# A change to a kernel

A Trainium2 kernel in raw Bass. Each change is traced through the code before it is run; then its result is given, and at the end why.

## The inputs

From the reference program:

~~~python
kernel_name = 'mk_gnn_ffn_d1_gnn_r32_d85fd0'
~~~

The reference program's inputs, by name, type and shape:

~~~text
x: float32 [625, 512]
src: int32 [10625]
dst: int32 [10625]
edge_type_8: int32 [10625]
L0_gnn_W_self: float32 [512, 512]
L0_gnn_b_self: float32 [512]
L0_gnn_W_rel: float32 [16, 512, 512]
L0_gnn_b_rel: float32 [16, 512]
L0_ffn_router_w: float32 [16, 512]
L0_ffn_gate_w: float32 [16, 512, 1024]
L0_ffn_up_w: float32 [16, 512, 1024]
L0_ffn_down_w: float32 [16, 1024, 512]
~~~

## The kernel

This version passes the check below. Parts that the changes do not touch are left out, as marked.

~~~python
from contextlib import ExitStack
import concourse.bass as bass
from concourse import mybir
F32 = mybir.dt.float32
F32R = mybir.dt.float32r
F16 = mybir.dt.float16
I32 = mybir.dt.int32
U32 = mybir.dt.uint32
ALU = mybir.AluOpType
ACT = mybir.ActivationFunctionType
AX = mybir.AxisListType
P = 128
N, D = 625, 512
TP, T = 125, 5
KC = D // P
R = 8
E = 10625
EP, EC = 125, 85
WIN = 18
NW = 36
# ... lines 21 to 29 left out
NX, F = 16, 1024
SLOTS = T * P
FC = F // P
MAXOV = (2 * N - NX) // P
TILES = NX + MAXOV
# ... lines 35 to 41 stand in the diff
    with ctx:
        def sb(name, shape, dt, c=ctx):
            return c.enter_context(nc.sbuf_tensor(name, shape, dt))
        def ps(name, shape, dt, c):
            return c.enter_context(nc.psum_tensor(name, shape, dt))
        def sem(name):
            return ctx.enter_context(nc.semaphore(name))
# ... lines 49 to 51 left out
        ident = sb("ident", [P, P], F32)
        ident16 = sb("ident16", [P, P], F16)
        ones = sb("ones", [P, P], F32)
        x_sb = sb("x_sb", [TP, T, D], F32)
        agg_whole = sb("agg_whole", [P, T, D], F32)
        agg_sb = agg_whole[0:TP]
# ... lines 58 to 61 left out
        before = sb("before", [TP, TP], F16)
        ones16 = sb("ones16", [TP, TP], F16)
        slot_iota = sb("slot_iota", [TP, P], F16)
# ... lines 65 to 84 stand in the diff
        t_full, wt_hi, wt_lo = sem("t_full"), sem("wt_hi"), sem("wt_lo")
        a_ready, at_ready = sem("a_ready"), sem("at_ready")
        h_full, h_hi, h_lo = sem("h_full"), sem("h_hi"), sem("h_lo")
# ... lines 88 to 97 stand in the diff
        slots_full, slots_ready, list_ready = sem("slots_full"), sem("slots_ready"), sem("list_ready")
        loaded = {k: [sem(f"{k}{i}_loaded") for i in range(2)] for k in "gud"}
# ... lines 100 to 117 left out
        def normalize(dve, xs, xn, nth, prepare=None):
            v = nc.vector
            for t in range(T + 1):
                if t < T:
                    if prepare:
                        link("dve", dve, prepare(t))
                    link("dve", dve, v.bn_stats(stats[:, t], xs[:, t]))
                    link("dve", dve, v.bn_aggr(meanvar[:, t], stats[:, t]))
                    v.tensor_scalar(rstd[:, t:t + 1], meanvar[:, t, 1:2], LN_EPS, None, ALU.add).then_inc(var_ready, 1)
                if t > 0:
                    dve.wait_ge(root_ready, T * nth + t)
                    link("dve", dve, v.reciprocal(rstd[:, t - 1:t], rstd[:, t - 1:t]))
                    v.tensor_scalar(xn[:, t - 1], xs[:, t - 1], meanvar[:, t - 1, 0:1], rstd[:, t - 1:t],
                                    ALU.subtract, ALU.mult).then_inc(ln_ready, 1)
        def root(act, nth, t):
            act.wait_ge(var_ready, T * nth + t + 1)
            nc.scalar.activation(rstd[:, t:t + 1], rstd[:, t:t + 1], ACT.Sqrt).then_inc(root_ready, 1)
        with ExitStack() as g:
# ... lines 136 to 151 stand in the diff
                e_src = sb("e_src", [EP, EC], I32, f)
                e_dst = sb("e_dst", [EP, EC + 1], I32, f)
                e_type = sb("e_type", [EP, EC], I32, f)
# ... lines 155 to 161 left out
                win_f = sb("win_f", [EP, NW + 1], F32, f)
                counts = sb("counts", [EP, NW + 2], F32, f)
                crow = sb("crow", [1, NW + 2], F32, f)
# ... lines 165 to 174 stand in the diff
                    return p_t[:, t, 0:KC * TP].rearrange("p (c n) -> p c n", c=KC)
# ... lines 176 to 192 stand in the diff
                                 e_pack[:].rearrange("p c k -> p (c k)")).then_inc(edges_stored, 16)
# ... lines 194 to 196 left out
                    sp.dma_start(y_dram[NX * P:TILES * P, :].rearrange("(c p) d -> p c d", p=P),
                                 zero_rows[:].unsqueeze(1).to_broadcast([P, MAXOV, D])).then_inc(later_cleared, 16)
                    for i in range(2):
                        sp.dma_start(stage_gate[:, 2 * i:2 * i + 2], gate_w[0].rearrange("(c p) f -> p c f", p=P)[:, 2 * i:2 * i + 2]
                                     ).then_inc(loaded["g"][i], 16)
# ... lines 202 to 208 stand in the diff
                    nc.gpsimd.iota(iota_i[:], [[1, PAIRS * KEYS]], base=0, channel_multiplier=0).then_inc(consts_ready, 1)
                    nc.gpsimd.memset(ones[:], 1.0).then_inc(consts_ready, 1)
                    pool.wait_ge(consts_ready, 3)
                    nc.gpsimd.affine_select(out=ident[:], in_=ones[:], compare_op=ALU.is_equal, fill=0.0, base=0,
# ... lines 213 to 220 stand in the diff
                    nc.gpsimd.iota(token_id_i[:], [[TP, T]], base=0, channel_multiplier=1)
                    link("pool", pool, nc.gpsimd.iota(expert_iota_i[:], [[1, NX]], base=0, channel_multiplier=0))
                    nc.gpsimd.tensor_copy(token_id[:], token_id_i[:])
                    nc.gpsimd.tensor_copy(expert_iota[:], expert_iota_i[:])
# ... lines 225 to 230 stand in the diff
                    dve.wait_ge(edge_loaded, 64)
                    dve.wait_ge(consts_ready, 2)
                    link("dve", dve, v.tensor_scalar(e_winf[:], e_dst[:, 0:EC], (WIN - 1) / 2, 1 / WIN, ALU.subtract, ALU.mult))
# ... lines 234 to 241 left out
                    v.tensor_copy(win_f[:], iota_i[0:EP, 0:NW + 1])
                    v.tensor_reduce(counts[:, NW + 1:NW + 2], below[:, 0, :], AX.X, ALU.add)
                    v.scalar_tensor_tensor(e_pack[:, :, 1], e_pair[:], -float(PAIR), e_src[:], ALU.mult, ALU.add)
# ... lines 245 to 255 stand in the diff
                    link("dve", dve, v.tensor_reduce(flags[:, 0:1], cdiff[:], AX.X, ALU.max))
                    link("dve", dve, v.tensor_scalar(flags[:, 1:2], flags[:, 0:1], float(CAP), None, ALU.is_gt))
                    link("dve", dve, v.tensor_tensor(flags[:, 2:3], flags[:, 1:2], crow[:, NW + 1:NW + 2], ALU.add))
# ... lines 259 to 289 stand in the diff
                src_hot = sb("src_hot", [P, 2, CH, PAIR], F16, f)
# ... lines 291 to 295 left out
                degree_t = sb("degree_t", [2 * R, N], F32, f)
                zero_row = sb("zero_row", [1, D], F32R, f)
# ... lines 298 to 304 stand in the diff
                    with nc.Block() as block:
# ... lines 306 to 336 stand in the diff
                            v.memset(zero_row[:].bitcast(F32), 0.0).then_inc(zero_ready, 1)
                            def window(q, k):
                                dve.wait_ge(win_loaded[k], 16 * q + 16)
                                if not (isinstance(q, int) and q == 0 and k < 2):
                                    dve.wait_ge(a_full, 4 * q + k - 1)
                                for c in range(CH):
                                    v.tensor_scalar(key_hot[:, k % 2, c], iota_row[:], win_key[:, bass.ds(4 * q + k, 1)],
                                                    win_edges[:, k, c, 0:1], ALU.add, ALU.is_equal)
# ... lines 345 to 371 stand in the diff
                            v.tensor_scalar(offs[:, 0:NW], offs[:, 0:NW], float(CAP), None, ALU.add)
                            def steps(r, last):
                                for n in range(2 * T):
# ... lines 375 to 383 stand in the diff
                            dve.wait_ge(deg_full, 1)
                            v.tensor_copy(degree_t[:, 0:4 * TP], p_tr[0:2 * R, 0:4 * TP])
                            v.tensor_copy(degree_t[:, 4 * TP:N], p_h[0:2 * R, 0, 0:TP]).then_inc(deg_copied, 1)
# ... lines 387 to 399 stand in the diff
                            def a_direct(r, st):
                                s.activation(lhs_a[:, st], a16[:, st, r, 0:N] if isinstance(r, int) else a16[:, st, bass.ds(r, 1), 0:N].rearrange("p a n -> p (a n)"),
                                             ACT.Copy, accum_out=degree[:, st, bass.ds(r, 1)]).then_inc(a_ready, 1)
                            def a_turned(r, dt, full):
                                act.wait_ge(t_full, full)
                                s.activation(lhs_at[:, dt].rearrange("p (t n) -> p t n", t=T), p_tr16[:, :, 0:TP], ACT.Copy,
                                             accum_out=degree[:, dt, bass.ds(r + R, 1)]).then_inc(at_ready, 1)
                            def store_counts(q, k):
                                act.wait_ge(a_full, 4 * q + k + 1)
                                for x in range(2):
                                    tiles = (T + 1 - x) // 2
                                    i = s.copy(a16[:, x::2, :, bass.ds((4 * q + k) * WIN, WIN)],
# ... lines 412 to 426 stand in the diff
                                    store_counts(q, k)
                            act.wait_ge(a_stored, NW)
# ... lines 429 to 449 stand in the diff
                            steps(R - 1, True)
# ... lines 451 to 460 stand in the diff
                                                    a16[:, st, bass.ds(r, 1), dt * TP:(dt + 1) * TP].rearrange("p a n -> p (a n)"),
                                                    ident16[0:TP, 0:TP])
                                i.then_inc(t_full, 1)
                            def split_product(o, slot, t, dc, start, stop):
                                at = slice(t * TP, (t + 1) * TP)
                                m.matmul(o, xt_hi[:, dc, at], wt_hi_sb[:, slot, dc], start=start, stop=False)
                                m.matmul(o, xt_hi[:, dc, at], wt_lo_sb[:, slot, dc], start=False, stop=False)
                                return m.matmul(o, xt_lo[:, dc, at], wt_hi_sb[:, slot, dc], start=False, stop=stop)
# ... lines 469 to 478 left out
                            def window(q, k):
                                pe.wait_ge(onehot_ready, 4 * q + k + 1)
                                if not (isinstance(q, int) and q == 0 and k < 2):
                                    pe.wait_ge(a_stored, 4 * q + k - 1)
                                for x in range(2):
                                    wide = (T + 1 - x) // 2 * KEYS
                                    for c in range(CH):
# ... lines 486 to 512 stand in the diff
                                    window(q, k)
                            pe.wait_ge(a_stored, NW)
                            pe.wait_ge(zero_ready, 1)
                            for t in range(T):
                                m.matmul(p_agg[0:TP, t], zero_row[:, 0:TP], zero_row[:], start=True, stop=False)
                            def steps(r, last):
# ... lines 519 to 542 stand in the diff
                                    else:
# ... lines 544 to 553 stand in the diff
                            steps(R - 1, True)
                            pe.wait_ge(at_ready, R * T)
                            pe.wait_ge(a_ready, R * T)
                            for t in range(T):
                                o = p_tr[0:2 * R, t * TP:(t + 1) * TP] if t < 4 else p_h[0:2 * R, 0, 0:TP]
                                i = m.transpose(o, degree[:, t], ident[0:TP, 0:TP])
# ... lines 560 to 566 stand in the diff
        with ExitStack() as g:
# ... lines 568 to 581 left out
            hs_lo = sb("hs_lo", [P, FC, P], F32R, g)
# ... lines 583 to 589 stand in the diff
            hot = sb("hot", [TP, 2, T, NX], F32, g)
# ... lines 591 to 618 left out
            def w_piece(k, e, i):
                w = w_dram[k][e] if isinstance(e, int) else w_dram[k][bass.ds(e, 1)].rearrange("a r f -> (a r) f")
                rows = w.shape[0] // 2
# ... lines 622 to 631 left out
            with ExitStack() as f:
                p_gate = ps("p_gate", [P, F], F32, f)
                p_up = ps("p_up", [P, F], F32, f)
                p_ht = ps("p_ht", [P, F], F32, f)
# ... lines 636 to 642 stand in the diff
                block = f.enter_context(nc.Block())
                @block.sync
                def _(sp):
# ... lines 646 to 697 left out
                    last = listed(n - 1)
                    for i in range(2):
                        sp.wait_ge(split_lo["g"], 2 * n - 1 + i)
                        sp.dma_start(as_down(half(stage["g"], "g", i)), w_piece("d", last, i)).then_inc(loaded["g"][i], 16)
                @block.gpsimd
                def _(pool):
                    q = nc.gpsimd
                    def gather(e, at):
                        q.tensor_copy(column[:], slot_token[:, bass.ds(at, 1)]).then_inc(column_copied, 1)
# ... lines 707 to 721 left out
                def _(dve):
# ... lines 723 to 730 stand in the diff
                        dve.wait_ge(split_hi[k], 2 * e + i + 1)
                        v.tensor_tensor(half(w_lo[k][:], k, i), staged(k, e, i), half(w_hi[k][:], k, i).bitcast(F32),
                                        ALU.subtract).then_inc(split_lo[k], 1)
                    def x_low(e):
                        dve.wait_ge(xt_hi_ready, e + 1)
                        v.tensor_tensor(xs_lo[:].rearrange("p c n -> p (c n)"), p_x[:], xs_hi[:].rearrange("p c n -> p (c n)").bitcast(F32),
                                        ALU.subtract).then_inc(xt_lo_ready, 1)
                    def hidden(e):
                        dve.wait_ge(done["u"], e + 1)
                        for i in range(2):
                            dve.wait_ge(silu_ready, 2 * e + i + 1)
                            v.tensor_tensor(hid[:, i * 512:(i + 1) * 512], silu[:, i * 512:(i + 1) * 512], p_up[:, i * 512:(i + 1) * 512],
                                            ALU.mult).then_inc(hid_ready, 1)
                    def h_low(e):
                        for i in range(2):
                            dve.wait_ge(ht_hi_ready, 2 * e + i + 1)
                            v.tensor_tensor(hs_lo[:, 4 * i:4 * i + 4].rearrange("p c n -> p (c n)"), p_ht[:, i * 512:(i + 1) * 512],
                                            hs_hi[:, 4 * i:4 * i + 4].rearrange("p c n -> p (c n)").bitcast(F32),
                                            ALU.subtract).then_inc(ht_lo_ready, 1)
# ... lines 750 to 765 left out
                    v.tensor_tensor(mask[:, 0:T], hot[:, 0], hot[:, 1], ALU.add).then_inc(mask_ready, 1)
                    v.tensor_tensor(gap[:], best[:, 1], best[:, 0], ALU.subtract).then_inc(gap_ready, 1)
# ... lines 768 to 821 left out
                    v.tensor_scalar(later_tiles[:], end[0:1, GROUPS - 1:GROUPS], float(NX), None, ALU.subtract).then_inc(list_ready, 1)
# ... lines 823 to 873 left out
                def _(act):
                    s = nc.scalar
                    def high(k, e, i, past=False):
# ... lines 877 to 882 left out
                        s.copy(half(w_hi[k][:], k, i), staged(k, e, i)).then_inc(split_hi[k], 1)
                    def x_high(e):
                        act.wait_ge(xt_full, e + 1)
                        s.copy(xs_hi[:].rearrange("p c n -> p (c n)"), p_x[:]).then_inc(xt_hi_ready, 1)
# ... lines 887 to 892 left out
                    def h_high(e):
                        for i in range(2):
                            act.wait_ge(ht_full, 2 * e + i + 1)
                            s.copy(hs_hi[:, 4 * i:4 * i + 4].rearrange("p c n -> p (c n)"), p_ht[:, i * 512:(i + 1) * 512]).then_inc(ht_hi_ready, 1)
                    def y_copy(e, first):
# ... lines 898 to 900 left out
                        s.copy(y_sb[:], p_y[:]).then_inc(y_copied, 1)
                        act.wait_ge(y_copied, e + 1)
                        act.dma_start(y_dram[bass.ds(e * P, P), :], y_sb[:]).then_inc(y_stored, 16)
                    def x2_copy(t):
                        act.wait_ge(x2_full, t + 1)
                        s.copy(xt2[:, t % 2].rearrange("p c n -> p (c n)"), p_t[t % 2]).then_inc(x2_copied, 1)
# ... lines 907 to 920 left out
                    s.copy(slot_token[:], p_slots).then_inc(slots_ready, 1)
# ... lines 922 to 961 left out
                    act.sem_inc(all_stored, 1)
# ... lines 963 to 972 stand in the diff
                            i = m.matmul(p_logits[:, t], xt2[:, t % 2, dc], router_t[:, dc], start=(dc == 0), stop=(dc == KC - 1))
# ... lines 974 to 1012 left out
                    def down(e, first, last=False):
                        key, at = ("g", e + 1) if last else ("d", e)
                        hi, lo = [as_down(w[key][:]) for w in (w_hi, w_lo)]
                        if not first:
                            pe.wait_ge(y_copied, e)
                        for c in range(FC):
                            if c % 4 == 0:
                                pe.wait_ge(ht_lo_ready, 2 * e + c // 4 + 1)
                                pe.wait_ge(split_lo[key], 2 * at + c // 4 + 1)
# ... lines 1022 to 1046 left out
            with ExitStack() as f:
                rows = [stage["g"].rearrange("p c f -> p (c f)")[0:TP, 0:T * D].rearrange("p (t d) -> p t d", t=T),
# ... lines 1049 to 1051 left out
                def _(pool):
                    for t in range(T):
                        for c, signal in enumerate((first_loaded, second_loaded)):
                            nc.gpsimd.indirect_dma_start(rows[c][:, t], None, y_dram,
                                                         bass.IndirectOffsetOnAxis(ap=y_at[:, c * T + t:c * T + t + 1].bitcast(U32), axis=0)
                                                         ).then_inc(signal[t], 16)
                @block.vector
                def _(dve):
                    v = nc.vector
                    for t in range(T):
# ... lines 1062 to 1064 left out
                        v.scalar_tensor_tensor(x_sb[:, t], rows[1][:, t], weight[:, 1, t:t + 1], x_sb[:, t], ALU.mult, ALU.add).then_inc(combined, 1)
                @block.sync
                def _(sp):
                    for t in range(T):
                        sp.wait_ge(combined, t + 1)
                        sp.dma_start(out[t * TP:(t + 1) * TP, :], x_sb[:, t]).then_inc(out_stored, 16)
                    sp.wait_ge(out_stored, 16 * T)
NAMES = ["x", "src", "dst", "edge_type_8", "L0_gnn_W_self", "L0_gnn_b_self", "L0_gnn_W_rel", "L0_gnn_b_rel",
         "L0_ffn_router_w", "L0_ffn_gate_w", "L0_ffn_up_w", "L0_ffn_down_w"]
def kernel(**inputs):
    import numpy as np
# ... lines 1076 to 1082 stand in the diff
    result = run_bass_kernel_spmd(nc, [arrays], core_ids=[0])
    return result.results[0]["out"]
~~~

## The check

Each version is built for the chip and then run in the instruction-level simulator with its race detector on. The run must end, and the outputs must be finite and agree with the reference within bounds. A version can fail by a data race, a semaphore race, a deadlock, NaN or inf, wrong values, a read of memory that it has not written, or a refusal by the build. The simulator fills memory that was never written with NaN and refuses most reads of bytes that still belong to an earlier tile.

## Change 1, to the kernel above

~~~diff
--- before.py
+++ after.py
@@ -35,7 +35,7 @@
 FIXED = 1
 AHEAD = 8
 GROUPS = NX + FIXED
-B_SELF = 32
+MAIN = 112
 LN_EPS = 1e-5
 def build(nc, x, src, dst, edge_type, w_self, b_self, w_rel, b_rel, router_w, gate_w, up_w, down_w, out):
     ctx = ExitStack()
@@ -65,20 +65,21 @@
         expert_iota = sb("expert_iota", [TP, NX], F32)
         tile_iota = sb("tile_iota", [1, TILES], F32)
         token_id = sb("token_id", [TP, T], F32)
-        router_sb = sb("router_sb", [NX, D], F32)
+        router_t = sb("router_t", [P, KC, NX], F32)
         chain = {e: sem(f"{e}_chain") for e in ("dve", "act", "pool")}
         consts_ready = sem("consts_ready")
         x_loaded = sem("x_loaded")
         edge_loaded = sem("edge_loaded")
         small_loaded = sem("small_loaded")
-        first_w_loaded = sem("first_w_loaded")
+        self_w_loaded, first_w_loaded = sem("self_w_loaded"), sem("first_w_loaded")
+        self_w_hi, self_w_lo, xt_ready = sem("self_w_hi"), sem("self_w_lo"), sem("xt_ready")
+        self_full, self_taken = sem("self_full"), sem("self_taken")
         edges_packed, edges_stored = sem("edges_packed"), sem("edges_stored")
         var_ready, root_ready, ln_ready = sem("var_ready"), sem("root_ready"), sem("ln_ready")
         tr_full, tr_hi, tr_lo = sem("tr_full"), sem("tr_hi"), sem("tr_lo")
         count_ready, count_full = sem("count_ready"), sem("count_full")
         zero_ready = sem("zero_ready")
         next_w_loaded = sem("next_w_loaded")
-        self_full, self_added = sem("self_full"), sem("self_added")
         win_loaded = [sem(f"win_loaded{i}") for i in range(4)]
         onehot_ready, a_full, a_stored = sem("onehot_ready"), sem("a_full"), sem("a_stored")
         wa_loaded, wb_loaded = sem("wa_loaded"), sem("wb_loaded")
@@ -88,10 +89,9 @@
         deg_full, deg_copied, agg_full = sem("deg_full"), sem("deg_copied"), sem("agg_full")
         agg_added = sem("agg_added")
         round_sems = range(zero_ready.num, agg_added.num + 1)
-        assert len(round_sems) == 25
+        assert len(round_sems) == 23
         route_consts = sem("route_consts")
         later_cleared = sem("later_cleared")
-        router_full, router_copied = sem("router_full"), sem("router_copied")
         x2_full, x2_copied, logits_full = sem("x2_full"), sem("x2_copied"), sem("logits_full")
         ln2_stored, gap_ready, exp_ready = sem("ln2_stored"), sem("gap_ready"), sem("exp_ready")
         mask_ready, rank_full, places_ready = sem("mask_ready"), sem("rank_full"), sem("places_ready")
@@ -136,16 +136,15 @@
             a16 = sb("a16", [TP, T, R, NPAD], F16, g)
             xt_hi = sb("xt_hi", [P, KC, N], F32R, g)
             xt_lo = sb("xt_lo", [P, KC, N], F32R, g)
-            w_nat = sb("w_nat", [P, 2, 4, D], F32, g)
+            w_nat = sb("w_nat", [P, 2, KC, D], F32, g)
             wt_hi_sb = sb("wt_hi_sb", [P, 2, KC, D], F32R, g)
             wt_lo_sb = sb("wt_lo_sb", [P, 2, KC, D], F32R, g)
             iota_row = sb("iota_row", [P, PAIRS * KEYS], F16, g)
             win_key = sb("win_key", [P, NW], F32, g)
             offs = sb("offs", [1, NW + 1], I32, g)
-            bias = sb("bias", [B_SELF + 1, D], F32, g)
-            first = sb("first", [P, 1], F32, g)
-            def load_first(sp, slot, signal):
-                sp.dma_start(w_nat[:, slot], (w_self if slot else w_rel[R]).rearrange("(c p) d -> p c d", p=P)).then_inc(signal, 16)
+            bias = sb("bias", [2 * R, D], F32, g)
+            def load_first(sp, signal):
+                sp.dma_start(w_nat[:, 0], w_rel[R].rearrange("(c p) o -> p c o", p=P)).then_inc(signal, 16)
             with ExitStack() as f:
                 xn = sb("xn", [TP, T, D], F32, f)
                 iota_i = sb("iota_i", [P, PAIRS * KEYS], I32, f)
@@ -165,10 +164,12 @@
                 cdiff = sb("cdiff", [1, NW], F32, f)
                 flags = sb("flags", [1, 4], F32, f)
                 zero_rows = sb("zero_rows", [P, D], F32, f)
+                bias_self = sb("bias_self", [1, D], F32, f)
                 token_id_i = sb("token_id_i", [TP, T], I32, f)
                 expert_iota_i = sb("expert_iota_i", [TP, NX], I32, f)
                 p_t = ps("p_t", [P, T, 512], F32, f)
                 p_count = ps("p_count", [P, 512], F32, f)
+                p_self = ps("p_self", [P, 2, 512], F32, f)
                 def token_columns(a, t):
                     return a[:, :, t * TP:(t + 1) * TP]
                 def turned(t):
@@ -176,17 +177,19 @@
                 block = f.enter_context(nc.Block())
                 @block.sync
                 def _(sp):
+                    rows = x.rearrange("(t p) d -> p t d", p=TP)
+                    sp.dma_start(x_sb[0:MAIN], rows[0:MAIN]).then_inc(x_loaded, 16)
+                    sp.dma_start(x_sb[MAIN:TP], rows[MAIN:TP]).then_inc(x_loaded, 16)
                     sp.dma_start(e_src[:], src.rearrange("(p c) -> p c", p=EP)).then_inc(edge_loaded, 16)
                     sp.dma_start(e_type[:], edge_type.rearrange("(p c) -> p c", p=EP)).then_inc(edge_loaded, 16)
                     sp.wait_ge(consts_ready, 1)
                     sp.dma_start(e_dst[0:EP - 1, :], bass.AP(dst.tensor, 0, [[EC, EP - 1], [1, EC + 1]])).then_inc(edge_loaded, 16)
                     sp.dma_start(e_dst[EP - 1:EP, 0:EC], dst[(EP - 1) * EC:E].rearrange("(a b) -> a b", a=1)).then_inc(edge_loaded, 16)
-                    sp.dma_start(x_sb[:], x.rearrange("(t p) d -> p t d", p=TP)).then_inc(x_loaded, 16)
-                    sp.dma_start(router_sb[:], router_w).then_inc(small_loaded, 16)
-                    sp.dma_start(bias[0:2 * R], b_rel).then_inc(small_loaded, 16)
-                    sp.dma_start(bias[B_SELF:B_SELF + 1], b_self.rearrange("(a d) -> a d", a=1)).then_inc(small_loaded, 16)
-                    load_first(sp, 1, first_w_loaded)
-                    load_first(sp, 0, first_w_loaded)
+                    sp.dma_start(w_nat[:, 1], w_self.rearrange("(c p) o -> p c o", p=P)).then_inc(self_w_loaded, 16)
+                    sp.dma_start(bias_self[:], b_self.rearrange("(a d) -> a d", a=1)).then_inc(small_loaded, 16)
+                    load_first(sp, first_w_loaded)
+                    sp.dma_start(bias[:], b_rel).then_inc(small_loaded, 16)
+                    sp.dma_start(router_t[:], router_w.rearrange("(c p) e -> p c e", p=P)).then_inc(small_loaded, 16)
                     sp.wait_ge(edges_packed, 1)
                     sp.wait_ge(consts_ready, 5)
                     sp.dma_start(edges_dram[0:E, :].rearrange("(p c) k -> p (c k)", p=EP),
@@ -202,7 +205,7 @@
                     sp.wait_ge(edges_stored, 32)
                     sp.wait_ge(later_cleared, 16)
                     sp.wait_ge(small_loaded, 48)
-                    sp.wait_ge(first_w_loaded, 32)
+                    sp.wait_ge(first_w_loaded, 16)
                 @block.gpsimd
                 def _(pool):
                     nc.gpsimd.memset(e_dst[:], 1 << 20).then_inc(consts_ready, 1)
@@ -213,8 +216,6 @@
                                             pattern=[[-1, P]], channel_multiplier=1).then_inc(consts_ready, 1)
                     nc.gpsimd.memset(e_pad[:], -1.0).then_inc(consts_ready, 1)
                     nc.gpsimd.memset(zero_rows[:], 0.0).then_inc(route_consts, 1)
-                    nc.gpsimd.memset(agg_sb[:], 0.0)
-                    nc.gpsimd.memset(first[:], 1.0)
                     nc.gpsimd.affine_select(out=before[:], in_=ones[0:TP, 0:TP], compare_op=ALU.is_gt, fill=0.0, base=0,
                                             pattern=[[1, TP]], channel_multiplier=-1)
                     nc.gpsimd.tensor_copy(ones16[:], ones[0:TP, 0:TP])
@@ -225,6 +226,10 @@
                     pool.wait_ge(consts_ready, 5)
                     nc.gpsimd.tensor_copy(slot_iota[:], iota_i[0:TP, 0:P])
                     nc.gpsimd.tensor_copy(tile_iota[:], iota_i[0:1, 0:TILES])
+                    for dc in range(KC):
+                        pool.wait_ge(self_w_hi, dc + 1)
+                        nc.gpsimd.tensor_tensor(wt_lo_sb[:, 1, dc], w_nat[:, 1, dc], wt_hi_sb[:, 1, dc].bitcast(F32),
+                                                ALU.subtract).then_inc(self_w_lo, 1)
                 @block.vector
                 def _(dve):
                     v = nc.vector
@@ -245,11 +250,22 @@
                     link("dve", dve, v.scalar_tensor_tensor(e_key[:], e_type[:], float(WIN), e_in[:], ALU.mult, ALU.add))
                     link("dve", dve, v.scalar_tensor_tensor(e_key[:], e_pair[:], float(KEYS), e_key[:], ALU.mult, ALU.add))
                     v.scalar_tensor_tensor(e_pack[:, :, 0], e_winf[:], float(KEY), e_key[:], ALU.mult, ALU.add).then_inc(edges_packed, 1)
+                    dve.wait_ge(x_loaded, 32)
+                    normalize(dve, x_sb, xn, 0)
+                    def low_columns(t):
+                        dve.wait_ge(tr_hi, t + 1)
+                        v.tensor_tensor(token_columns(xt_lo, t), turned(t), token_columns(xt_hi, t).bitcast(F32),
+                                        ALU.subtract).then_inc(xt_ready, 1)
+                    def take_self(t):
+                        dve.wait_ge(self_full, t + 1)
+                        v.tensor_copy(agg_sb[:, t], p_self[0:TP, t % 2]).then_inc(self_taken, 1)
+                    for t in range(T):
+                        low_columns(t)
                     link("dve", dve, v.tensor_tensor(below[:], e_winf[:].unsqueeze(1).to_broadcast([EP, NW + 1, EC]),
                                                     win_f[:].unsqueeze(2).to_broadcast([EP, NW + 1, EC]), ALU.is_lt))
                     v.tensor_reduce(counts[:, 0:NW + 1], below[:], AX.X, ALU.add).then_inc(count_ready, 1)
-                    dve.wait_ge(x_loaded, 16)
-                    normalize(dve, x_sb, xn, 0)
+                    take_self(0)
+                    take_self(1)
                     dve.wait_ge(count_full, 1)
                     link("dve", dve, v.tensor_copy(crow[:], p_count[0:1, 0:NW + 2]))
                     link("dve", dve, v.tensor_tensor(cdiff[:], crow[:, 1:NW + 1], crow[:, 0:NW], ALU.subtract))
@@ -259,31 +275,50 @@
                     link("dve", dve, v.tensor_scalar(flags[:, 3:4], flags[:, 2:3], 0.0, None, ALU.is_equal))
                     v.tensor_scalar(offs[:, 0:NW], crow[:, 0:NW], flags[:, 3:4], None, ALU.mult)
                     v.tensor_scalar(offs[:, NW:NW + 1], flags[:, 3:4], float(1 - ROUNDS), float(ROUNDS), ALU.mult, ALU.add)
-                    for t in range(T):
-                        dve.wait_ge(tr_hi, t + 1)
-                        v.tensor_tensor(token_columns(xt_lo, t), turned(t), token_columns(xt_hi, t).bitcast(F32),
-                                        ALU.subtract)
+                    for t in range(2, T):
+                        take_self(t)
                 @block.scalar
                 def _(act):
                     s = nc.scalar
                     for t in range(T):
                         root(act, 0, t)
-                    act.wait_ge(consts_ready, 4)
-                    s.copy(ident16[:], ident[:])
+                    act.wait_ge(self_w_loaded, 16)
+                    for dc in range(KC):
+                        s.copy(wt_hi_sb[:, 1, dc], w_nat[:, 1, dc]).then_inc(self_w_hi, 1)
                     for t in range(T):
                         act.wait_ge(tr_full, t + 1)
                         s.copy(token_columns(xt_hi, t), turned(t)).then_inc(tr_hi, 1)
+                    act.wait_ge(consts_ready, 4)
+                    s.copy(ident16[:], ident[:])
                 @block.tensor
                 def _(pe):
                     m = nc.tensor
-                    pe.wait_ge(count_ready, 1)
                     pe.wait_ge(consts_ready, 4)
-                    m.matmul(p_count[0:1, 0:NW + 2], ones[0:EP, 0:1], counts[:], start=True, stop=True).then_inc(count_full, 1)
                     for t in range(T):
                         pe.wait_ge(ln_ready, t + 1)
                         for dc in range(KC):
                             i = m.transpose(p_t[:, t, dc * TP:(dc + 1) * TP], xn[:, t, dc * P:(dc + 1) * P], ident[0:TP, 0:TP])
                         i.then_inc(tr_full, 1)
+                    def self_product(t):
+                        if t >= 2:
+                            pe.wait_ge(self_taken, t - 1)
+                        o, at = p_self[0:TP, t % 2], slice(t * TP, (t + 1) * TP)
+                        m.matmul(o, ones[0:1, 0:TP], bias_self[:], start=True, stop=False)
+                        pe.wait_ge(xt_ready, t + 1)
+                        for dc in range(KC):
+                            m.matmul(o, xt_hi[:, dc, at], wt_hi_sb[:, 1, dc], start=False, stop=False)
+                            m.matmul(o, xt_lo[:, dc, at], wt_hi_sb[:, 1, dc], start=False, stop=False)
+                            if t == 0:
+                                pe.wait_ge(self_w_lo, dc + 1)
+                            i = m.matmul(o, xt_hi[:, dc, at], wt_lo_sb[:, 1, dc], start=False, stop=(dc == KC - 1))
+                        i.then_inc(self_full, 1)
+                    pe.wait_ge(small_loaded, 16)
+                    self_product(0)
+                    self_product(1)
+                    pe.wait_ge(count_ready, 1)
+                    m.matmul(p_count[0:1, 0:NW + 2], ones[0:EP, 0:1], counts[:], start=True, stop=True).then_inc(count_full, 1)
+                    for t in range(2, T):
+                        self_product(t)
             with ExitStack() as f:
                 win_edges = sb("win_edges", [P, 4, CH, 2], F32, f)
                 key_hot = sb("key_hot", [P, 2, CH, PAIRS * KEYS], F16, f)
@@ -298,7 +333,6 @@
                 p_agg = ps("p_agg", [P, T, 512], F32, f)
                 p_h = ps("p_h", [P, 2, 512], F32, f)
                 p_tr = ps("p_tr", [P, 512], F32, f)
-                p_first = [p_tr[:], p_agg[:, 4], p_h[:, 1], p_h[:, 0]]
                 p_tr16 = p_tr[0:TP].bitcast(F16)[:, 0:T * (TP + 1)].rearrange("p (t n) -> p t n", t=T)
                 rounds = nc.values_load(offs[0:1, NW:NW + 1], min_val=1, max_val=ROUNDS)
                 with nc.Fori(0, rounds):
@@ -306,31 +340,28 @@
                         @block.sync
                         def _(sp):
                             def w_load(slot, m, signal):
-                                sp.dma_start(w_nat[:, slot], w_rel[m].rearrange("(c p) d -> p c d", p=P)
+                                sp.dma_start(w_nat[:, slot], w_rel[m].rearrange("(c p) o -> p c o", p=P)
                                              if isinstance(m, int) else
-                                             w_rel[bass.ds(m, 1)].rearrange("a (c p) d -> p (a c) d", p=P)).then_inc(signal, 16)
+                                             w_rel[bass.ds(m, 1)].rearrange("a (c p) o -> p (a c) o", p=P)).then_inc(signal, 16)
                             def window(q, k):
                                 at = sp.value_load(offs[0:1, bass.ds(4 * q + k, 1)], min_val=0, max_val=EDGES - CAP)
                                 sp.dma_start(win_edges[:, k], edges_dram[bass.ds(at, CAP), :].rearrange("(p c) k -> p c k", c=CH)
                                              ).then_inc(win_loaded[k], 16)
                             for k in range(4):
                                 window(0, k)
-                            sp.wait_ge(t_full, KC)
                             w_load(1, 0, wb_loaded)
                             with sp.Fori(1, NW // 4) as q:
                                 for k in range(4):
                                     sp.wait_ge(onehot_ready, 4 * q + k - 3)
                                     window(q, k)
                             with sp.Fori(0, R - 1) as r:
-                                sp.wait_ge(t_full, 13 * r + 8)
+                                sp.wait_ge(wt_lo, 8 * r + KC)
                                 w_load(0, r + R + 1, wa_loaded)
-                                sp.wait_ge(t_full, 13 * r + 15)
+                                sp.wait_ge(wt_lo, 8 * r + 2 * KC)
                                 w_load(1, r + 1, wb_loaded)
-                            sp.wait_ge(t_full, 13 * (R - 1) + 8)
-                            load_first(sp, 0, next_w_loaded)
-                            sp.wait_ge(t_full, 13 * (R - 1) + 15)
-                            load_first(sp, 1, next_w_loaded)
-                            sp.wait_ge(next_w_loaded, 32)
+                            sp.wait_ge(wt_lo, 8 * (R - 1) + KC)
+                            load_first(sp, next_w_loaded)
+                            sp.wait_ge(next_w_loaded, 16)
                         @block.vector
                         def _(dve):
                             v = nc.vector
@@ -345,27 +376,18 @@
                                 for c in range(CH):
                                     i = v.tensor_scalar(src_hot[:, k % 2, c], iota_row[:, 0:PAIR], win_edges[:, k, c, 1:2], None, ALU.is_equal)
                                 i.then_inc(onehot_ready, 1)
-                            def w_low(slot, dc, hi, bank=p_tr[:]):
+                            def w_low(slot, dc, hi):
                                 dve.wait_ge(wt_hi, hi)
-                                v.tensor_tensor(wt_lo_sb[:, slot, dc], bank, wt_hi_sb[:, slot, dc].bitcast(F32),
+                                v.tensor_tensor(wt_lo_sb[:, slot, dc], w_nat[:, slot, dc], wt_hi_sb[:, slot, dc].bitcast(F32),
                                                 ALU.subtract).then_inc(wt_lo, 1)
                             def h_low(n, hi):
                                 dve.wait_ge(h_hi, hi)
                                 v.tensor_tensor(h_lo_sb[:, n % 2], p_h[0:TP, n % 2], h_hi_sb[:, n % 2].bitcast(F32),
                                                 ALU.subtract).then_inc(h_lo, 1)
-                            for dc in range(KC):
-                                w_low(1, dc, dc + 1, p_first[dc])
-                            for q in range(T + 1):
-                                for k in range(4):
-                                    window(q, k)
-                                    if q > 0 and k == 1:
-                                        dve.wait_ge(self_full, q)
-                                        v.scalar_tensor_tensor(agg_sb[:, q - 1], p_h[0:TP, (q - 1) % 2], first[0:TP], agg_sb[:, q - 1],
-                                                               ALU.mult, ALU.add).then_inc(self_added, 1)
-                                    if q == T and k >= 2:
-                                        for dc in (2 * k - 4, 2 * k - 3):
-                                            w_low(0, dc, KC + dc + 1, p_first[dc])
-                            with dve.Fori(T + 1, NW // 4) as q:
+                            for k in range(4):
+                                window(0, k)
+                                w_low(0, k, k + 1)
+                            with dve.Fori(1, NW // 4) as q:
                                 for k in range(4):
                                     window(q, k)
                             h_low(0, 1)
@@ -375,9 +397,9 @@
                                     if n < 2 * T - 1 or not last:
                                         h_low(n + 1, 10 * r + n + 2)
                                     if n < KC:
-                                        w_low(1, n, 8 * r + 8 + n + 1)
+                                        w_low(1, n, 8 * r + KC + n + 1)
                                     if n >= T and n < T + KC and not last:
-                                        w_low(0, n - T, 8 * r + 12 + n - T + 1)
+                                        w_low(0, n - T, 8 * r + 2 * KC + n - T + 1)
                             with dve.Fori(0, R - 1) as r:
                                 steps(r, False)
                             steps(R - 1, True)
@@ -387,13 +409,11 @@
                             for t in range(T):
                                 dve.wait_ge(agg_full, t + 1)
                                 v.tensor_tensor(agg_sb[:, t], agg_sb[:, t], p_agg[0:TP, t], ALU.add).then_inc(agg_added, 1)
-                            v.memset(first[:], 0.0)
                         @block.scalar
                         def _(act):
                             s = nc.scalar
-                            def w_high(slot, dc, full, bank=p_tr[:]):
-                                act.wait_ge(t_full, full)
-                                s.copy(wt_hi_sb[:, slot, dc], bank).then_inc(wt_hi, 1)
+                            def w_high(slot, dc):
+                                s.copy(wt_hi_sb[:, slot, dc], w_nat[:, slot, dc]).then_inc(wt_hi, 1)
                             def h_high(n, full):
                                 act.wait_ge(h_full, full)
                                 s.copy(h_hi_sb[:, n % 2], p_h[0:TP, n % 2]).then_inc(h_hi, 1)
@@ -412,15 +432,10 @@
                                                p_agg[0:TP, 2 * (k % 2) + x, 0:tiles * KEYS].rearrange("p (t r d) -> p t r d", t=tiles, r=R))
                                 i.then_inc(a_stored, 1)
                             for dc in range(KC):
-                                w_high(1, dc, dc + 1, p_first[dc])
-                            with act.Fori(0, T) as q:
+                                w_high(0, dc)
+                            with act.Fori(0, T + 1) as q:
                                 for k in range(4):
                                     store_counts(q, k)
-                            for k in range(4):
-                                store_counts(T, k)
-                                if k < 2:
-                                    for dc in (2 * k, 2 * k + 1):
-                                        w_high(0, dc, KC + dc + 1, p_first[dc])
                             h_high(0, 1)
                             with act.Fori(T + 1, NW // 4) as q:
                                 for k in range(4):
@@ -429,21 +444,20 @@
                             for st in range(T):
                                 a_direct(0, st)
                             def steps(r, last):
-                                base = 13 * r + 8
-                                g = 0
                                 for n in range(2 * T):
                                     if n < 2 * T - 1 or not last:
                                         h_high(n + 1, 10 * r + n + 2)
                                     if n < KC:
-                                        g += 1
-                                        w_high(1, n, base + g)
+                                        if n == 0:
+                                            act.wait_ge(wb_loaded, 16 * r + 16)
+                                        w_high(1, n)
                                     if n < T:
-                                        g += 1
-                                        a_turned(r, n, base + g)
+                                        a_turned(r, n, T * r + n + 1)
                                     if n >= T and not last:
                                         if n < T + KC:
-                                            g += 1
-                                            w_high(0, n - T, base + g)
+                                            if n == T:
+                                                act.wait_ge(wa_loaded, 16 * r + 16)
+                                            w_high(0, n - T)
                                         a_direct(r + 1, n - T)
                             with act.Fori(0, R - 1) as r:
                                 steps(r, False)
@@ -451,10 +465,6 @@
                         @block.tensor
                         def _(pe):
                             m = nc.tensor
-                            def w_turn(slot, dc, bank=p_tr[:]):
-                                for oc in range(4):
-                                    i = m.transpose(bank[:, oc * P:(oc + 1) * P], w_nat[:, slot, oc, dc * P:(dc + 1) * P], ident[:])
-                                i.then_inc(t_full, 1)
                             def a_turn(r, dt):
                                 for st in range(T):
                                     i = m.transpose(p_tr16[:, st, 0:TP],
@@ -486,27 +496,12 @@
                                         i = m.matmul(p_agg[0:TP, 2 * (k % 2) + x, 0:wide], src_hot[:, k % 2, c, x * TP:(x + 1) * TP],
                                                      key_hot[:, k % 2, c, 0:wide], start=(c == 0), stop=(c == CH - 1))
                                 i.then_inc(a_full, 1)
-                            for dc in range(KC):
-                                w_turn(1, dc, p_first[dc])
-                            for t in range(T):
-                                if t >= 2:
-                                    pe.wait_ge(self_added, t - 1)
-                                if t == 0:
-                                    pe.wait_ge(wt_lo, KC)
-                                m.matmul(p_h[0:TP, t % 2], ones[B_SELF:B_SELF + 1, 0:TP], bias[B_SELF:B_SELF + 1], start=True, stop=False)
+                            with pe.Fori(0, T) as q:
                                 for k in range(4):
-                                    i = split_product(p_h[0:TP, t % 2], 1, t, k, start=False, stop=(k == KC - 1))
-                                    if k == KC - 1:
-                                        i.then_inc(self_full, 1)
-                                    window(t, k)
+                                    window(q, k)
                             for k in range(4):
                                 window(T, k)
-                                if k == 1:
-                                    pe.wait_ge(self_added, T)
-                                if k < 2:
-                                    w_turn(0, 2 * k, p_first[2 * k])
-                                    w_turn(0, 2 * k + 1, p_first[2 * k + 1])
-                            pe.wait_ge(wt_lo, 2 * KC)
+                            pe.wait_ge(wt_lo, KC)
                             h_product(0)
                             with pe.Fori(T + 1, NW // 4) as q:
                                 for k in range(4):
@@ -519,24 +514,10 @@
                                 for n in range(2 * T):
                                     if n < 2 * T - 1 or not last:
                                         if n + 1 == T:
-                                            pe.wait_ge(wt_lo, 8 * r + 12)
+                                            pe.wait_ge(wt_lo, 8 * r + 2 * KC)
                                         if n + 1 == 2 * T:
-                                            pe.wait_ge(wt_lo, 8 * r + 16)
+                                            pe.wait_ge(wt_lo, 8 * r + 3 * KC)
                                         h_product((n + 1) % (2 * T))
-                                    if n < KC:
-                                        if n == 0:
-                                            pe.wait_ge(wb_loaded, 16 * r + 16)
-                                            pe.wait_ge(wt_lo, 8 * r + 8)
-                                        else:
-                                            pe.wait_ge(at_ready, 5 * r + n)
-                                        w_turn(1, n)
-                                    if T <= n < T + KC and not last:
-                                        if n == T:
-                                            pe.wait_ge(wa_loaded, 16 * r + 16)
-                                            pe.wait_ge(at_ready, 5 * r + T)
-                                        else:
-                                            pe.wait_ge(wt_lo, 8 * r + 12 + n - T)
-                                        w_turn(0, n - T)
                                     pe.wait_ge(h_lo, 10 * r + n + 1)
                                     if n < T:
                                         pe.wait_ge(a_ready, 5 * r + n + 1)
@@ -544,10 +525,7 @@
                                         pe.wait_ge(at_ready, 5 * r + n - T + 1)
                                     add_messages(n)
                                     if n < T:
-                                        if n < KC:
-                                            pe.wait_ge(wt_lo, 8 * r + 8 + n + 1)
-                                        else:
-                                            pe.wait_ge(at_ready, 5 * r + n)
+                                        pe.wait_ge(at_ready, 5 * r + n)
                                         a_turn(r, n)
                             with pe.Fori(0, R - 1) as r:
                                 steps(r, False)
@@ -560,7 +538,7 @@
                             i.then_inc(deg_full, 1)
                             pe.wait_ge(deg_copied, 1)
                             for t in range(T):
-                                m.matmul(p_agg[0:TP, t], degree_t[:, t * TP:(t + 1) * TP], bias[0:2 * R],
+                                m.matmul(p_agg[0:TP, t], degree_t[:, t * TP:(t + 1) * TP], bias[:],
                                          start=False, stop=True).then_inc(agg_full, 1)
                     nc.all_engine_barrier(sems_to_clear=round_sems)
         w_dram = {"g": gate_w, "u": up_w, "d": down_w}
@@ -583,7 +561,6 @@
             y_sb = sb("y_sb", [P, D], F32, g)
             ahead = [a.rearrange("p (c f) -> p c f", f=F)
                      for a in (agg_whole[:].rearrange("p t d -> p (t d)")[:, 0:2 * F], gate_ahead[:])]
-            router_t = sb("router_t", [P, KC, NX], F32, g)
             logits = sb("logits", [TP, T, NX], F32, g)
             rest = sb("rest", [TP, T, NX], F32, g)
             cand = sb("cand", [TP, T, NX], F32, g)
@@ -636,7 +613,6 @@
                 p_x = ps("p_x", [P, 512], F32, f)
                 p_y = ps("p_y", [P, 512], F32, f)
                 p_t = [p_gate[:, 0:KC * TP], p_gate[:, 512:512 + KC * TP]]
-                p_router = p_y[:, 0:KC * NX].rearrange("p (c e) -> p c e", c=KC)
                 p_logits = p_up[0:TP, 0:T * NX].rearrange("p (t e) -> p t e", t=T)
                 p_rank = p_ht[0:TP, 0:(T + 1) * NX].rearrange("p (t e) -> p t e", t=T + 1)
                 p_slots = p_up[:, 512:512 + T * NX]
@@ -723,8 +699,6 @@
                     v = nc.vector
                     def add_relu(t):
                         return v.scalar_tensor_tensor(x_sb[:, t], agg_sb[:, t], 0.0, x_sb[:, t], ALU.max, ALU.add)
-                    dve.wait_ge(router_full, 1)
-                    v.tensor_copy(router_t[:], p_router).then_inc(router_copied, 1)
                     v.memset(mask[:, T], 0.0)
                     normalize(dve, x_sb, xn2, 1, add_relu)
                     def low(k, e, i):
@@ -963,10 +937,6 @@
                 @block.tensor
                 def _(pe):
                     m = nc.tensor
-                    for dc in range(KC):
-                        i = m.transpose(p_router[:, dc], router_sb[:, dc * P:(dc + 1) * P], ident[0:NX, 0:NX])
-                    i.then_inc(router_full, 1)
-                    pe.wait_ge(router_copied, 1)
                     def token_logits(t):
                         pe.wait_ge(x2_copied, t + 1)
                         for dc in range(KC):
@@ -1076,7 +1046,8 @@
     from concourse import bacc
     from concourse.bass_utils import run_bass_kernel_spmd
     nc = bacc.Bacc("TRN2", target_bir_lowering=False, num_devices=1)
-    arrays = {f"in_{n}": np.ascontiguousarray(inputs[n]) for n in NAMES}
+    turned = {"L0_gnn_W_self": (1, 0), "L0_gnn_W_rel": (0, 2, 1), "L0_ffn_router_w": (1, 0)}
+    arrays = {f"in_{n}": np.ascontiguousarray(np.transpose(inputs[n], turned[n]) if n in turned else inputs[n]) for n in NAMES}
     args = [nc.dram_tensor(n, a.shape, mybir.dt.from_np(a.dtype), kind="ExternalInput").ap() for n, a in arrays.items()]
     out = nc.dram_tensor("out", (N, D), F32, kind="ExternalOutput").ap()
     build(nc, *args, out)
~~~

### Trace

1. The diff, hunk by hunk.
- Constants: `B_SELF` goes, `MAIN = 112` comes.
- Declarations: `router_sb` becomes `router_t` [P, KC, NX]. New semaphores are `self_w_loaded`, `self_w_hi`, `self_w_lo`, `xt_ready`, `self_full` and `self_taken`. `self_added` and the router pair go. The range length becomes 23.
- Scope g: `w_nat` [P, 2, KC, D], `bias` [16, D]; `first` goes.
- Prologue scope: `bias_self` [1, D], and `p_self` with two banks.
- Prologue sync: x in two DMAs, `w_self` into slot 1, then `bias_self`, `w_rel[R]`, `bias` and `router_t`. The last wait on `first_w_loaded` is 16.
- Prologue Pool: two memsets go, the low parts of W_self come.
- Prologue DVE: normalize moves earlier; `low_columns` and `take_self` come.
- Prologue ACT: high parts of W_self. Prologue PE: `self_product`, with the count matmul after two of them.
- Round: weight transposes and the self product go. Waits are renumbered on `wt_lo`, `t_full`, `wa_loaded` and `wb_loaded`. PE windows become `pe.Fori(0, T)` plus `window(T, k)`.
- FFN block: the router transpose goes. Host: three arrays are transposed.

2. Layout. Formerly PE turned W[o, d] into [d, dc, o]. Now the host gives W^T[d, o] and `"(c p) o -> p c o"` puts row 128c+p at partition p, chunk c, which is the same arrangement. `(0, 2, 1)` does this per relation. Router `(1, 0)` gives [512, 16], read as [128, 4, 16], matching `router_t[:, dc]`. This closes.

3. Is 23 right? `zero_ready`, `next_w_loaded`, 4 `win_loaded`, 3 for onehot/a, 2 for wa/wb, `t_full`/`wt_hi`/`wt_lo`, `a_ready`/`at_ready`, 3 for h, `deg_full`/`deg_copied`/`agg_full`, `agg_added`: 1+1+4+3+2+3+2+3+3+1 = 23. The old range also held `self_full` and `self_added`, 25. The assert holds.

4. PSUM in the prologue: `p_t` 5 banks, `p_count` 1, `p_self` 2, total 8. That fits exactly. SBUF: persistent space loses 2048 bytes and gains 256, and scope f gains 2048. The growth is too small to need a sum.

5. x load. `rows[0:MAIN]` and `rows[MAIN:TP]` cover 0..111 and 112..124. Both raise `x_loaded`, but the reader waits for the total: `dve.wait_ge(x_loaded, 32)`. Only both complete DMAs can reach 32.

6. W_self. ACT waits `self_w_loaded` 16, the semaphore's only DMA. Pool waits `self_w_hi` dc+1 and reads only SBUF, which Pool may do. PE waits `xt_ready` t+1, which follows `tr_hi`, raised by ACT after its four weight copies; the Trainium skill, "TensorE: Matmul & The Clock Gate", gives ACT a strict FIFO. For low parts PE waits `self_w_lo` dc+1 at t = 0. Both operands are written before they are read.

7. `p_self` reuse. t = 0 takes bank 0, t = 1 bank 1, and t = 2 waits `self_taken` 1, raised by `take_self(0)`. t = 4 waits 3. DVE computes `counts` before `take_self(0)`, and PE runs `self_product(0)`, `(1)` and the count matmul before t = 2. DVE waits `count_full` after `take_self(1)`. There is no cycle. `take_self` writes all 125 rows of each `agg_sb[:, t]`, so the removed zero memset is not missed. The product is added once, outside the rounds, so `first` is not needed.

8. `bias_self`. Writer: `sp.dma_start(bias_self[:], ...).then_inc(small_loaded, 16)`. Then, with no wait between, come `load_first(sp, first_w_loaded)`, `sp.dma_start(bias[:], b_rel).then_inc(small_loaded, 16)` and the `router_t` DMA, also `.then_inc(small_loaded, 16)`. The sum is 48. PE does `pe.wait_ge(small_loaded, 16)` and then reads `bias_self[:]` in `m.matmul(o, ones[0:1, 0:TP], bias_self[:], start=True, stop=False)`.
Does 16 prove that the first of three DMAs landed? sp issues all three before it stops at `edges_packed`, so all can be in flight together. The Trainium skill, "DMA: Bandwidth & Descriptors", states that completion is not FIFO per issuing engine, and that two DMAs in flight on one semaphore can fill each other's count. `bias` has 16 partitions and can use 16 SDMA engines; its sixteen increments alone reach 16. `router_t` with 128 partitions can do the same. The `bias_self` DMA may use fewer engines, with its remainder written at once.
Does another wait order it? Before the first bias matmul PE waits only on `consts_ready` 4, `ln_ready` up to 5 and this one. `ln_ready` follows `x_loaded` 32, which covers earlier DMAs only. `xt_ready` comes after the bias matmul and carries no DMA of this group. sp's `small_loaded` 48 wait is at its own tail and PE does not see it. So the wait can be met by increments of different DMAs, and the read is then unordered with the write. The suspicion stands. On a usual timing the data has probably landed long before, so values need not be wrong.

9. Round, slot reload. `wt_lo` is 4 after the first `w_low(0, k)`, 8r+8 after slot 1, 8r+12 after slot 0. sp waits 8r+4 before reloading slot 0 and 8r+8 before slot 1; at r = 0 these are 4 and 8, at r = 3 they are 28 and 32. The last is 60 before `load_first`, and slot 0 for r = 7 was split at 8·6+12 = 60. ACT waits `wb_loaded` 16r+16 and `wa_loaded` 16r+16, with one DMA in flight on each. DVE follows by `wt_hi`: 8r+5.. and 8r+9... These match.

10. Overwriting `wt_hi_sb` under PE. At n = 0 ACT first does `h_high(1, ...)`, waiting `h_full` 10r+2, so the preceding r's slot 1 products are done. At n = 5 it waits 10r+7, past products 0..4 of slot 0. Closed by those waits, although `t_full` no longer guards them.

11. `a_turn`. `t_full` now counts T per r; ACT waits T·r+n+1. PE waits `at_ready` 5r+n before writing `p_tr`; at r = 0, n = 0 that is 0, at r = 7, n = 4 it is 39. `wt_lo` 8r+8 is needed at PE n = 4, and DVE gives it at n = 3. 8r+12 is needed at n = 9 and given at n = 8. No deadlock appears.

12. Windows on PE. `with pe.Fori(0, T) as q` makes q a register value, so `isinstance(q, int)` is false, and the first trip executes `pe.wait_ge(a_stored, 4 * q + k - 1)` with q = 0, k = 0: a target of -1. The old code skipped it by a Python q of 0, and DVE still peels q = 0. For k = 1 the target is 0. A signed comparison passes at once; any other would hang or be refused. The Trainium skill does not say how a negative target behaves, so this stays a risk, not a finding.

13. Router and biases later. `router_t` and `bias` are covered by sp's total wait of 48 before the block ends. `bias[:]` and `degree_t` both have 16 partitions starting at 0. Fine.

14. Weighing. The wait of step 8 is met first, in the prologue, and its ambiguity exists on every schedule, since three DMAs share the semaphore and the threshold is one third of the total. The negative target of step 12 comes later and its behaviour is unknown. The same gap could be named a data race on `bias_self`, but its cause is a wait that different increments can meet. The forecast is a semaphore race on `small_loaded`.

Verdict before the run: it fails with a semaphore race (chance of passing: 12 in 100).

### Result

The version failed with a semaphore race.

~~~text
SemaphoreRace: PE (I-270) waits for semaphore $106 small_loaded >= 16, which can be met by SP (I-60) (incremented it to 16) and also by SP (I-63) (incremented it to 48): on hardware the wait may pass after either.
~~~

## Trying a fix

Step 8 found it: PE (I-270) is the wait for `small_loaded` 16 before `bias_self` is read, SP (I-60) is likely the `bias_self` DMA and SP (I-63) the `router_t` one. A repair is a target that only the full total of 48 meets.

~~~diff
--- before.py
+++ after.py
@@ -313,5 +313,5 @@
                             i = m.matmul(o, xt_hi[:, dc, at], wt_lo_sb[:, 1, dc], start=False, stop=(dc == KC - 1))
                         i.then_inc(self_full, 1)
-                    pe.wait_ge(small_loaded, 16)
+                    pe.wait_ge(small_loaded, 48)
                     self_product(0)
                     self_product(1)
~~~

Three DMAs add 16 each, so 48 proves that `bias_self` has landed whatever the order of completion. SP issues all three before it waits for `edges_packed`, and none of them depends on this PE wait, so no cycle arises. No semaphore or space is added. The remaining risk is the target of -1 on `a_stored` in the first trip of `pe.Fori(0, T)`, which the first failure may have hidden. A pass is likelier than not. Chance of passing: 84 in 100.

The patched version stopped with an error in the simulator.

~~~text
ValueError: sem-ge-reg wait on semaphore #132 (a_stored) compares with register PE_tmp_1213 = -1, which the hardware reads as unsigned 4294967295. A wait value must be between 0 and 2147483647.
~~~

### A second try, on top of the first

The race on `small_loaded` is no longer reported, and a second fault that it hid now shows. The message says that register `PE_tmp_1213` holds -1 as the target of a wait on `a_stored`, and that the hardware reads it as 4294967295. The line is `pe.wait_ge(a_stored, 4 * q + k - 1)` in PE's `window`. The change moved the first windows into `with pe.Fori(0, T) as q`, so q is no Python int, the test that skips the wait is never true, and q = 0, k = 0 gives 0 + 0 - 1 = -1. Step 12 named this risk. A repair can run the windows of q = 0 with a Python 0, which skips the waits for k = 0 and 1. Peeling them before the loop does so, as DVE does. SP and DVE start their window loops at 1, and ACT adds 1, so no other window loop goes below zero.

~~~diff
--- before.py
+++ after.py
@@ -497,5 +497,7 @@
                                                      key_hot[:, k % 2, c, 0:wide], start=(c == 0), stop=(c == CH - 1))
                                 i.then_inc(a_full, 1)
-                            with pe.Fori(0, T) as q:
+                            for k in range(4):
+                                window(0, k)
+                            with pe.Fori(1, T) as q:
                                 for k in range(4):
                                     window(q, k)
~~~

The peeled windows skip the wait for k = 0 and 1 and wait for 1 and 2 at k = 2 and 3. The loop then starts at q = 1 with a target of 3, so none is negative. PE still runs 4 + 16 + 4 windows before `h_product(0)`, so `a_full` keeps its counts and ACT and DVE stay in step. No space or semaphore is added. What remains is a third fault in the rounds or later, which neither run reached; a pass is likely. Chance of passing: 88 in 100.

The patched version passed the check.

The run confirms both hunks together; the patched version was not run on a chip. Waiting for 48 cures the race but adds more order than needed: PE's first bias matmul now also waits for `bias` and `router_t`, so that overlap is given up. A semaphore for `bias_self` alone would keep it. The peel cures the negative target and gives up nothing of the loop from q = 1.

## Why change 1 failed

The first rule is the one that step 8 applies. A wait for some of the DMAs on a semaphore is safe only if each increment that it does not count is ordered after the wait or after the increments that it counts. The DMAs of `bias` and `router_t` were ordered after neither. Before the change, the printed lines waited on `small_loaded` only for its full total. A chip could read `bias_self` before it has landed; no run here measured how often.

The second rule is in the message of the first try: a wait target held in a register is read as unsigned, so a negative one is not met at once. The earlier kernel was protected because its first windows on PE ran with a Python integer, which skipped those waits.

The trace in hindsight. The forecast was right about the first failure, and step 8 decided it. Step 1 is wrong in two details that do not bear on the failure. It lists `self_full` as new, but the diff moves it out of the range of `round_sems`, as step 3 implies. It also calls the waits on `wa_loaded` and `wb_loaded` renumbered, but they moved from PE to ACT with the same target, `16 * r + 16`. The result of the change itself settles step 8. Step 12's doubt was settled by the first try: the negative target was refused, so it was a second fault of the change and not merely a risk. Step 11 let a target of 0 pass at r = 0, n = 0. That holds: 0 lies within the range that the message allows, and the patched version passed with that wait in place.

To carry over. When a change adds a wait for part of a semaphore's total, check whether another DMA on that semaphore can raise it before the wait has passed and before the DMAs that the wait counts have completed. If so, wait for the total that includes that DMA, or give the DMA that is needed early its own semaphore. A DMA that is issued only after the counted ones have completed does no harm. When a Python loop becomes a register loop, recompute each wait target at the first trip, since a test that skipped a wait may no longer apply.
